# A change to a kernel

A Trainium2 kernel in Tile. Each change is traced through the code before it is run; then its result is given, and at the end why.

## The inputs

From the reference program:

~~~python
kernel_name = 'mk_gnn_preln_d2_gnn_r8_997d68'
~~~

The reference program's inputs, by name, type and shape:

~~~text
x: float32 [6250, 128]
src: int32 [100000]
dst: int32 [100000]
edge_attr_128: float32 [100000, 128]
L0_gnn_W1: float32 [2, 128, 128]
L0_gnn_b1: float32 [2, 128]
L0_gnn_gamma: float32 [2, 128]
L0_gnn_beta: float32 [2, 128]
L0_gnn_W2: float32 [2, 128, 128]
L0_gnn_b2: float32 [2, 128]
L1_gnn_w1a: float32 [128, 128]
L1_gnn_b1a: float32 [128]
L1_gnn_w1b: float32 [128, 128]
L1_gnn_b1b: float32 [128]
L1_gnn_eps1: float32 []
L1_gnn_w2a: float32 [128, 128]
L1_gnn_b2a: float32 [128]
L1_gnn_w2b: float32 [128, 128]
L1_gnn_b2b: float32 [128]
L1_gnn_eps2: float32 []
~~~

## The kernel

This version passes the check below. Parts that the changes do not touch are left out, as marked.

~~~python
from contextlib import ExitStack
import numpy as np
import concourse.bass as bass
import concourse.tile as tile
from concourse import mybir
from concourse._compat import with_exitstack
F32 = mybir.dt.float32
F16 = mybir.dt.float16
BF16 = mybir.dt.bfloat16
I32 = mybir.dt.int32
AF = mybir.ActivationFunctionType
ALU = mybir.AluOpType
AX = mybir.AxisListType
P = 128
D = 128
LN_EPS = 1e-5
BN_EPS = 1e-5
G = 8
W = 152
AHEAD = 3
BEHIND = 1
CB = 4
KG = 71
UE = 256
UT = UE // P
UG = P * G // UE
WP = 512
WC = WP // 2
WU = 30
QB = 7
RANKS = 9
class Plan:
    def __init__(self, n_nodes: int, n_edges: int):
        self.n_nodes, self.n_edges = n_nodes, n_edges
        self.windows, self.widths, self.halves, u, begins = [], [], [], 0, 0.0
        while u < UG * KG:
# ... lines 37 to 40 left out
            begins = max(begins, self.reach(u * UE, (u + k - 1) * UE, 2.5))
            self.halves.append((len(self.windows), 0, u, k))
            if k < n:
                self.halves.append((len(self.windows), 1, u + k, n - k))
            self.windows.append(u)
            self.widths.append(min(WP, 2 * int(np.ceil(self.reach(u * UE, (u + n) * UE) / 2))))
            u += n
        self.over = 2 * (int(begins + WU - WC) // 2 + 1)
    def reach(self, a: int, b: int, deviations: float = 4) -> float:
        nodes = self.n_nodes * ((b / self.n_edges) ** 2 - (a / self.n_edges) ** 2)
        return nodes * (1 + deviations / max(b - a, 1) ** 0.5) + (2 if deviations > 0 else -2)
    def below(self, e: int) -> int:
        q = e / self.n_edges
        return int(self.n_nodes * (q * q - 8 * q * (q * (1 - q) / self.n_edges) ** 0.5)) - 1
    def above(self, e: int) -> int:
        q = e / self.n_edges
        return int(self.n_nodes * (q * q + 8 * q * (q * (1 - q) / self.n_edges) ** 0.5)) + 2
    def unit(self, u: int) -> int:
        return min(WU, int(2 * np.ceil(self.reach(u * UE, (u + 1) * UE) / 2)))
    def group(self, s: int) -> int:
        b = min((s + 1) * P * G, self.n_edges)
        return min(W, int(8 * np.ceil(self.reach(s * P * G, b) / 8)))
def runs(widths):
    first = 0
    for i in range(1, len(widths) + 1):
        if i == len(widths) or widths[i] != widths[first]:
            yield first, i - first, widths[first]
            first = i
@with_exitstack
def gnn_kernel(ctx: ExitStack, tc: tile.TileContext, t: dict, out: bass.AP):
    nc = tc.nc
    x, src, dst, edge_attr = t["x"], t["src"], t["dst"], t["edge_attr_128"]
    N, E = x.shape[0], src.shape[0]
    NB = -(-N // P)
    NF = N // P
    assert 0 < N % (CB * P) < P
    GE = P * G
    NGF = E // GE
    RG = next(k for k in range(1, G + 1) if (E - NGF * GE) % k == 0 and (E - NGF * GE) <= k * P)
    RP = (E - NGF * GE) // RG
    assert RP > 0
    NG = NGF + 1
    assert NG <= P and KG < NGF
    NCH = -(-NB // CB)
    NX = N // P
    LX = max(q for q in range(1, 7) if NX % q == 0)
    NW = -(-N // W)
    NU, NUA = KG * UG, NG * UG
    NT = KG * G
    NQ = -(-NB // QB)
    assert NB == NQ * QB
    plan = Plan(N, E)
    windows, halves = plan.windows, plan.halves
# ... lines 94 to 96 left out
    WT = WC + plan.over
    CODES = NB * max(plan.unit(u) for u in range(NU))
    MID = CODES // 2
    const = ctx.enter_context(tc.tile_pool(name="const", bufs=1))
    big = ctx.enter_context(tc.tile_pool(name="big", bufs=1))
    dram = ctx.enter_context(tc.tile_pool(name="dram", bufs=1, space=bass.MemoryType.DRAM))
    ps_e = ctx.enter_context(tc.tile_pool(name="ps_e", bufs=2, space=bass.MemoryType.PSUM))
    ps_c = ctx.enter_context(tc.tile_pool(name="ps_c", bufs=1, space=bass.MemoryType.PSUM))
    psum = ctx.enter_context(ExitStack())
    ps_a = psum.enter_context(tc.tile_pool(name="ps_a", bufs=3, space=bass.MemoryType.PSUM))
    ps_n = psum.enter_context(tc.tile_pool(name="ps_n", bufs=1, space=bass.MemoryType.PSUM))
    gine_pools = ctx.enter_context(ExitStack())
    small = ctx.enter_context(tc.tile_pool(name="small", bufs=3))
    work = ctx.enter_context(tc.tile_pool(name="work", bufs=3))
    edge = gine_pools.enter_context(tc.tile_pool(name="edge", bufs=1))
    acc = big.tile([P, N + WC], F32)
    srcs = big.tile([P, NG * G], I32)
    dloc = big.tile([P, NG, G], F32)
    slo = big.tile([P, NT], F32)
    code = big.tile([P, NT], F32)
    brow = const.tile([1, NG], I32)
    hrow = const.tile([1, len(windows)], I32)
    urow = const.tile([1, NU], I32)
    wrow = const.tile([1, NG], I32)
    total = const.tile([1, 1], I32)
    tables = [dram.tile([N, D if i < 2 else 3 * D], F32 if i < 2 else BF16, name=f"table{i}")
              for i in range(4)]
    again = [tables[0]] + [dram.tile([N, D], F32, name=f"again{i}") for i in range(1, 4)]
    resid = dram.tile([N, D], F32, name="resid")
    counts = [dram.tile([P, NQ, QB, w], F16, name=f"counts{c}") for c, w in enumerate(plan.widths)]
    def chunks():
        for c in range(NCH):
            b0 = c * CB
            n0 = b0 * P
            yield c, b0, n0, min(CB * P, N - n0)
    def nodes_of(w):
        nb = w // P
        whole = [slice(j, (P - 1) * nb + j + 1, nb) for j in range(nb)]
        return whole + ([slice(nb * P, w)] if w % P else [])
    def rows_io(eng, view, tl, b0, w, store):
        n0, nb = b0 * P, w // P
        pairs = []
        if nb:
            pairs.append((view[n0 : n0 + nb * P].rearrange("(p b) d -> p b d", p=P), tl[:, :nb, :]))
        if w % P:
            pairs.append((view[n0 + nb * P : n0 + w], tl[: w % P, nb, :]))
        for d, s in pairs:
            eng.dma_start(d, s) if store else eng.dma_start(s, d)
    def load_nodes(view, b0, w):
        xs = work.tile([P, CB, D], F32, name="xs", bufs=5)
        if w % P:
            nc.vector.memset(xs[:, w // P, :], 0.0)
        rows_io(nc.sync, view, xs, b0, w, False)
        return xs
    def by_group(pool, v, name):
        a = pool.tile([NG, GE], I32, name=name)
        m = NGF // 32 * 32
        nc.vector.memset(a[m:], -1)
        nc.sync.dma_start(a[:m], v[: m * GE].rearrange("(g e) -> g e", e=GE))
        nc.sync.dma_start(a[m:NGF], v[m * GE : NGF * GE].rearrange("(g e) -> g e", e=GE))
        nc.sync.dma_start(a[NGF:, : E - NGF * GE], v[NGF * GE :].rearrange("(o e) -> o e", o=1))
        return a
    def of_last(v):
        return v[NGF * GE :].rearrange("(p j) -> p j", j=RG)
    def size(s):
        return (P, G) if s < NGF else (RP, RG)
    def in_order():
        return tc.manual_schedule(engines={
            mybir.EngineType.DVE, mybir.EngineType.PE, mybir.EngineType.Activation,
            mybir.EngineType.SP, mybir.EngineType.Pool})
# ... lines 167 to 169 left out
    pre = first.enter_context(tc.tile_pool(name="prep", bufs=1))
    def first_rows(v):
        return (v[: P * NX].rearrange("(p b) d -> p b d", p=P),
                v[P * NX :].rearrange("(p b) d -> p b d", b=1))
    x_rows, x_over = first_rows(x)
    table_rows, table_over = first_rows(tables[0])
    x_first = pre.tile([P, NX, D], F32)
    x_last = pre.tile([N - P * NX, 1, D], F32)
# ... lines 178 to 186 left out
    d_last = pre.tile([P, G], I32)
# ... lines 188 to 190 left out
    def reached(end, places, edges):
        return next((at for at in places if plan.below(at * edges) >= end), None)
# ... lines 193 to 195 left out
    diff = const.tile([P, P], I32)
    nc.gpsimd.iota(diff, pattern=[[1, P]], base=0, channel_multiplier=-1)
    ident = const.tile([P, P], F32)
    nc.vector.tensor_scalar(ident, diff, 0.0, None, op0=ALU.is_equal)
    ident16 = const.tile([P, P], F16)
    nc.vector.tensor_copy(ident16, ident)
    ident_b = const.tile([P, P], BF16)
    nc.vector.tensor_copy(ident_b, ident)
    iota = const.tile([P, W], F32)
    nc.gpsimd.iota(iota, pattern=[[1, W]], base=0, channel_multiplier=0,
                   allow_small_or_imprecise_dtypes=True)
    numbers = ps_c.tile([P, 2 * 512], F32)
    cols = numbers[:, 2 * 512 - W :]
    nc.vector.tensor_copy(cols, iota)
    more = const.tile([P, NW], F32)
    nc.gpsimd.iota(more, pattern=[[W, NW]], base=W, channel_multiplier=0,
                   allow_small_or_imprecise_dtypes=True)
    ones = const.tile([1, P], F32)
    nc.vector.memset(ones, 1.0)
    eps_ln = const.tile([P, 1], F32)
    nc.vector.memset(eps_ln, LN_EPS)
    eps_bn = const.tile([P, 1], F32)
    nc.vector.memset(eps_bn, BN_EPS)
    nc.gpsimd.memset(acc, 0.0)
    def bank_a():
        return ps_a.tile([P, 512], F32, name="pa")
    def bank_e():
        return ps_e.tile([P, 512], F32, name="pe")
    def bank_n():
        return ps_n.tile([P, 512], F32, name="pn")
    def norm(xs, then=None):
        n, nb = xs.shape[0], xs.shape[1]
        st = small.tile([P, 6, 6], F32, name="st")
        mv = small.tile([P, 6, 2], F32, name="mv")
# ... lines 230 to 233 left out
        rs = small.tile([P, 2, 6], F32, name="rs")
        nc.scalar.activation(rs[:n, 0, :nb], mv[:n, :nb, 1], AF.Sqrt, bias=eps_ln[:n], scale=1.0)
        def finish(to):
            nc.vector.reciprocal(rs[:n, 0, :nb], rs[:n, 0, :nb])
            nc.vector.scalar_tensor_tensor(rs[:n, 1, :nb], mv[:n, :nb, 0], -1.0, rs[:n, 0, :nb],
                                           op0=ALU.mult, op1=ALU.mult)
            for j in range(nb):
                bias, scale = rs[:n, 1, j : j + 1], rs[:n, 0, j : j + 1]
                if then is not None and j < (nb + 1) // 2:
                    nc.scalar.activation(to[:, j, :], xs[:, j, :], AF.Relu, bias=bias, scale=scale)
                else:
                    nc.gpsimd.tensor_scalar(to[:, j, :], xs[:, j, :], scale, bias, op0=ALU.mult,
                                            op1=ALU.add)
            if then is not None:
                if nb > 1:
                    late = to[:, (nb + 1) // 2 :]
                    nc.gpsimd.tensor_scalar_max(late, late, 0.0)
                then()
        return finish
    def product(bank, w_t, rhs, w):
        p = bank()
        nc.tensor.matmul(p[:, :w], w_t, rhs, start=True, stop=True)
        return p[:, :w]
    def rows_of(bank, z, w):
        pt = bank().rearrange("p (b d) -> p b d", d=D)
        for j, at_j in enumerate(nodes_of(w)):
            nc.tensor.transpose(pt[: min(P, w - j * P), j, :], z[:, at_j], ident)
        return pt
    def as_rows(bank, y, w_t, w):
        pt = bank().rearrange("p (b d) -> p b d", d=D)
        for j, at_j in enumerate(nodes_of(w)):
            nc.tensor.matmul(pt[: min(P, w - j * P), j, :], y[:, at_j], w_t, start=True, stop=True)
        return pt
    def parts_of(w):
        if w // P:
            yield P, slice(0, w // P)
        if w % P:
            yield w % P, slice(w // P, w // P + 1)
    def staged(*stages, over=None):
        steps = Steps(stages)
        for chunk in list(chunks()) if over is None else over:
            steps.begin(chunk)
            steps.step()
        steps.end()
    class Steps:
        def __init__(self, stages):
            self.stages, self.under_way, self.done = stages, [], set()
        def begin(self, chunk):
            if any(not at[1] for at in self.under_way):
                self.step()
            self.under_way.append([chunk, 0, None])
        def step(self):
            parts = []
            for at in self.under_way:
                stage = self.stages[at[1]]
                parts += [(rank, at, part) for rank, part in (
                    stage if isinstance(stage, tuple) else ((RANKS, stage),))]
                at[1] += 1
            for _, at, part in sorted(parts, key=lambda p: p[0]):
                at[2] = part(*at[0], at[2])
            self.done.update(at[0][0] for at in self.under_way if at[1] == len(self.stages))
            self.under_way = [at for at in self.under_way if at[1] < len(self.stages)]
        def end(self):
            while self.under_way:
                self.step()
    cols16 = numbers[:, : 2 * 512 - W].bitcast(F16)
    assert CODES <= cols16.shape[-1]
    row = const.tile([P, 1], F32)
    nc.gpsimd.iota(row, pattern=[[0, 1]], base=-MID, channel_multiplier=1,
                   allow_small_or_imprecise_dtypes=True)
    for b in range(0, CODES, P):
        n = min(P, CODES + CODES % 2 - b)
        blk = small.tile([P, P], F16, name="blk", bufs=2)
# ... lines 307 to 309 left out
    def transposed(f, j, step, n):
        p_t = bank_a()
        v = f[:n, j : j + (P - 1) * step + 1 : step]
        nc.tensor.transpose(p_t[:, :n], v, ident[:n, :n])
        return p_t[:, :n]
    sg = pre.tile([NG, GE], F32)
# ... lines 316 to 318 left out
    def norm_first(b, got):
        if b < NX:
            xs, to = x_first[:, b : b + LX], table_rows[:, b : b + LX]
        else:
            xs, to = x_last[:], table_over
        finish = norm(xs, lambda: nc.sync.dma_start(to, xs))
        return lambda: finish(xs)
    staged(norm_first, lambda b, finish: finish(), over=[(b,) for b in range(0, NX + 1, LX)])
    with tc.tile_pool(name="prep2", bufs=1) as pre2:
        dg = pre.tile([NG, GE], F32)
        nc.vector.tensor_copy(dg, di)
        high = pre2.tile([NG, GE], F32)
        nc.vector.tensor_scalar(high, dg, 0.0, 1.0e6, op0=ALU.is_lt, op1=ALU.mult)
        nc.vector.tensor_add(high, high, dg)
        ends = pre2.tile([NG, 3 + 2 * UG], F32)
# ... lines 334 to 338 left out
        steps = pre2.tile([NG, GE - 1], F32)
        nc.vector.tensor_tensor(steps, high[:, 1:], high[:, : GE - 1], ALU.subtract)
        nc.vector.tensor_reduce(ends[:, 2:3], steps, AX.X, ALU.min)
        span = pre2.tile([NG, 1], F32)
        nc.vector.tensor_tensor(span, ends[:, 1:2], ends[:, 0:1], ALU.subtract)
        reach = pre2.tile([NG, NW], F32)
        extra = pre2.tile([NG, 1], F32)
        nc.vector.tensor_scalar(reach, more[:NG, :], span, None, op0=ALU.is_le, op1=ALU.add,
                                accum_out=extra)
        def in_rows(cols, name):
            p_r = bank_e()
            for i, col in enumerate(cols):
                nc.tensor.matmul(p_r[:1, i * NG : (i + 1) * NG], col, ident[:NG, :NG],
                                 start=True, stop=True)
            r = pre2.tile([1, len(cols), NG], F32, name=name)
            nc.vector.tensor_copy(r.rearrange("o c g -> o (c g)"), p_r[:1, : len(cols) * NG])
            return r
        of_group = in_rows([ends[:, i : i + 1] for i in range(3)] + [extra], "of_group")
        lo_r = in_rows([lo[:, i : i + 1] for i in range(UG)], "lo_r")
        hi_r = in_rows([hi[:, i : i + 1] for i in range(UG)], "hi_r")
        lo_u = pre2.tile([1, NUA], F32)
        nc.vector.tensor_copy(lo_u.rearrange("o (g h) -> o g h", h=UG), lo_r.rearrange("o h g -> o g h"))
        hi_u = pre2.tile([1, NUA], F32)
# ... lines 362 to 365 left out
        room = pre2.tile([1, NUA], F32)
        diff_r = pre2.tile([1, NUA], F32)
        bad = pre2.tile([1, 10], F32)
        def worst(i, n):
            nc.vector.tensor_reduce(bad[:, i : i + 1], diff_r[:, :n], AX.X, ALU.max)
# ... lines 371 to 380 left out
        first_u = pre2.tile([1, NU], F32)
# ... lines 382 to 409 left out
        for i, (u, end) in enumerate(early):
            nc.vector.tensor_scalar(diff_r[:, i : i + 1], lo_u[:, u : u + 1], -1.0, float(end - 1),
                                    op0=ALU.mult, op1=ALU.add)
        nc.vector.tensor_scalar_add(diff_r[:, len(early) : len(early) + 1], hi_u[:, NU - 1 : NU],
                                    -float(gathered_from))
        worst(6, len(early) + 1)
        for s in range(NCH - 1 - BEHIND):
            u = UG * (s + 1) - 1
            nc.vector.tensor_scalar_add(diff_r[:, s : s + 1], hi_u[:, u : u + 1],
                                        -float(CB * P * (s + 1 + BEHIND)))
        worst(7, NCH - 1 - BEHIND)
        some = pre2.tile([1, 1], F32)
        nc.vector.tensor_reduce(some, bad, AX.X, ALU.max)
        nc.vector.tensor_scalar(total, some, 0.0, None, op0=ALU.is_ge)
        nc.vector.tensor_tensor(diff_r[:, :NU], lo_u[:, :NU], first_u, ALU.subtract)
        nc.vector.tensor_scalar(urow, diff_r[:, :NU], float(WT - WU), 0.0, op0=ALU.min, op1=ALU.max)
        def spread(r, n):
            p_b = bank_e()
            nc.tensor.matmul(p_b[:, :n], ones, r, start=True, stop=True)
            return p_b[:, :n]
        base_all = pre2.tile([P, NG], F32)
# ... lines 431 to 437 left out
        def by_tile(f, name):
            v = pre2.tile([P, KG, G], F32, name=name)
            for j in range(G):
                nc.vector.tensor_copy(v[:, :, j], transposed(f, j * P, 1, KG))
            return v
        s_t = by_tile(sg, "s_t").rearrange("p g j -> p (g j)")
        d_t = by_tile(dg, "d_t")
        whole_i = pre2.tile([P, NT], I32)
        def whole(v, bits, name):
            f = pre2.tile([P, NT], F32, name=name)
            nc.vector.tensor_copy(whole_i, v)
            nc.vector.tensor_scalar(whole_i, whole_i, bits, None, op0=ALU.arith_shift_right)
            nc.vector.tensor_copy(f, whole_i)
            return f
# ... lines 452 to 454 left out
        inside = pre2.tile([P, NT], F32)
        nc.vector.scalar_tensor_tensor(inside, chunk, -float(CB * P), s_t, op0=ALU.mult, op1=ALU.add)
        place = whole(inside, bits, "place")
        block = pre2.tile([P, NT], F32)
        nc.vector.scalar_tensor_tensor(block, place, -float(CB), inside, op0=ALU.mult, op1=ALU.add)
        in_last = pre2.tile([P, NT], F32)
        nc.vector.tensor_scalar(in_last, s_t, float((NCH - 1) * CB * P), None, op0=ALU.is_ge)
        nc.vector.tensor_tensor(inside, inside, place, ALU.subtract)
        nc.vector.tensor_tensor(inside, inside, in_last, ALU.mult)
# ... lines 464 to 478 left out
    vrows = const.tile([12, D], F32)
    at, r = {}, 0
    for name in vec_names:
        v = t[name]
        n = v.shape[0] if len(v.shape) == 2 else 1
        nc.sync.dma_start(vrows[r : r + n, :], v if n > 1 else v.rearrange("(l d) -> l d", l=1))
        at[name] = r
        r += n
    p_v = bank_a()
    nc.tensor.transpose(p_v[:, :12], vrows, ident[:12, :12])
    vcols = const.tile([P, 12], F32)
    nc.vector.tensor_copy(vcols, p_v[:, :12])
    def vec(name, layer=0):
        return vcols[:, at[name] + layer : at[name] + layer + 1]
    w0 = {}
    for name in ("L0_gnn_W1", "L0_gnn_W2"):
        w0[name] = const.tile([D, 2, D], F32, name=name)
        nc.sync.dma_start(w0[name], t[name].rearrange("l i o -> i l o"))
    w1 = {}
    with tc.tile_pool(name="raws", bufs=2) as raws:
        for name in ("w1a", "w1b", "w2a", "w2b"):
            raw = raws.tile([D, D], F32, name="wraw")
            nc.sync.dma_start(raw, t["L1_gnn_" + name])
            p_w = bank_a()
            nc.tensor.transpose(p_w[:, :D], raw, ident)
            w1[name] = const.tile([D, D], F32, name=name)
            nc.vector.tensor_copy(w1[name], p_w[:, :D])
    own = {}
    for name in ("eps1", "eps2"):
        e = t["L1_gnn_" + name]
        own[name] = const.tile([P, 1], F32, name=name)
        nc.sync.dma_start(own[name], bass.AP(tensor=e.tensor, offset=e.offset, ap=[[0, P], [1, 1]]))
        nc.vector.tensor_scalar_add(own[name], own[name], 1.0)
    bias_rows = {}
    for name, layer in (("L0_gnn_b2", 0), ("L1_gnn_b2b", 0)):
        b = t[name]
        bias_rows[name] = const.tile([P, 1, D], F32, name=f"rows_{name}")
        nc.sync.dma_start(bias_rows[name], bass.AP(tensor=b.tensor, offset=b.offset,
                                                   ap=[[0, P], [D, 1], [1, D]]))
    full_rows = edge_attr[: NGF * GE].rearrange("(g p j) d -> g p (j d)", p=P, j=G)
    rest_rows = edge_attr[NGF * GE :].rearrange("(p j) d -> p (j d)", j=RG)
    def load_rows(pool, g, bufs):
        rows = pool.tile([P, G, D], F32, name="rows", bufs=bufs)
        to = rows.rearrange("p g d -> p (g d)")
        if isinstance(g, int) and g == NGF:
            nc.sync.dma_start(to[:RP, : RG * D], rest_rows)
        elif isinstance(g, int):
            nc.sync.dma_start(to, full_rows[g])
        else:
            nc.sync.dma_start(to, full_rows[bass.ds(g, 1)].rearrange("o p f -> (o p) f"))
        return rows
    def in_parts(table):
        return table.shape[-1] == 3 * D
    def gather(pool, table, n, k, idx, bufs):
        width, kind = (3 * D, BF16) if in_parts(table) else (D, F32)
        g = pool.tile([P, G, width], kind, name="g", bufs=bufs)
        for j in range(k):
            nc.gpsimd.indirect_dma_start(
                out=g[:n, j, :], out_offset=None, in_=table,
                in_offset=bass.IndirectOffsetOnAxis(ap=idx[:n, j : j + 1], axis=0))
        return g
    def places(pool, table, dl, w):
        onehot = pool.tile([P, G, W], BF16 if in_parts(table) else F32, name="onehot",
                           bufs=3)[:, :, :w]
        nc.vector.tensor_tensor(onehot, cols[:, None, :w].to_broadcast([P, G, w]),
                                dl[:, :, None].to_broadcast([P, G, w]), ALU.is_equal)
        return onehot
    def additions(g, n, k, rows):
        return [lambda at=slice(j, min(j + 2, k)): nc.vector.tensor_add(
            g[:n, at], g[:n, at], rows[:n, at]) for j in range(0, k, 2)]
    def sums(g, n, k, onehot, adds, pool):
        if adds is not None:
            m = pool.tile([P, G, D], F32, name="m", bufs=1)
        half = (k // 2 + 1) // 2 * 2
        steps = [slice(0, k)] if k == G else [slice(0, half), slice(half, k)]
        pe = bank_e()[:, : onehot.shape[-1]]
        for at in steps:
            if adds is not None:
                while adds and 2 * (-(-k // 2) - len(adds)) < at.stop:
                    adds.pop(0)()
                nc.scalar.activation(m[:n, at], g[:n, at], AF.Relu)
            v = g if adds is None else m
            for j in range(at.start, at.stop):
                for f in range(0, v.shape[-1], D):
                    nc.tensor.matmul(pe, v[:n, j, f : f + D], onehot[:n, j, :], start=j + f == 0,
                                     stop=j == k - 1 and f == v.shape[-1] - D)
        return pe
    class Places:
        def __init__(self, row, most):
            self.row, self.most, self.got = row, most, {}
        def ready(self, s):
            if s not in self.got:
                e = min(s + 8, self.row.shape[-1])
                _, got = nc.values_load_multi_w_load_instructions(
                    self.row[0:1, s:e], engines=[mybir.EngineType.DVE], min_val=0, max_val=self.most,
                    skip_runtime_bounds_check_because="the row is clamped to these bounds on chip")
                self.got = dict(zip(range(s, e), got))
        def at(self, s, w):
            self.ready(s)
            return bass.ds(self.got[s], w)
    class Columns(Places):
        def __init__(self, bases, most=N):
            super().__init__(bases, most)
            self.late = []
        def add(self, s, sums):
            a = acc[:, self.at(s, sums.shape[-1])]
            nc.vector.tensor_add(a, a, sums)
        def later(self, s, sums, behind):
            self.late.append((s, sums))
            while len(self.late) > behind:
                self.add(*self.late.pop(0))
    class Counter:
        def __init__(self, pool, zero):
            self.pool, self.zero = pool, zero
            self.at = Places(urow, WT - WU)
            self.wins, self.late, self.chores = {}, [], []
            self.clear(0)
            self.some_chores(len(self.chores))
            self.clear(1)
        def clear(self, h):
            if h < len(halves):
                win = self.wins[h] = self.pool.tile([P, NB, WT], F16, name="win", bufs=2)
                flat = win.rearrange("p b w -> p (b w)").bitcast(F32)
                n = flat.shape[-1] // NQ
                for q in range(NQ):
                    self.chores.append(lambda v=flat[:, q * n : (q + 1) * n], n=n: nc.scalar.copy(
                        v, self.zero.to_broadcast([P, n])))
        def leave(self, h):
            cols = half_cols[h]
            stored = counts[halves[h][0]][:, :, :, cols]
            v = self.wins[h].rearrange("p (q b) w -> p q b w", b=QB)[:, :, :, : cols.stop - cols.start]
            carried = h + 1 < len(halves) and halves[h + 1][1]
            if carried:
                over, to = self.wins[h][:, :, WC:], self.wins[h + 1][:, :, : plan.over]
            def chore(q):
                nc.sync.dma_start(stored[:, q], v[:, q])
                if carried:
                    b = slice(q * QB, (q + 1) * QB)
                    nc.vector.tensor_add(to[:, b], to[:, b], over[:, b])
            self.chores += [lambda q=q: chore(q) for q in range(NQ)]
        def flush(self):
            while self.late:
                u, b, n, w, pa = self.late.pop(0)
                v = self.wins[half_of[u]][:, b : b + n, self.at.at(u, w)]
                nc.vector.tensor_add(v, v, pa[:, : n * w].rearrange("p (b w) -> p b w", w=w))
        def count(self, u, between):
            w = plan.unit(u)
            width = NB * w
            los, ats = [], []
            for j in range(UT):
                col = u * UT + j
                lo_j = self.pool.tile([P, P], F16, name="lo_j", bufs=2 * UT)
                nc.vector.tensor_scalar(lo_j, cols16[:, MID : MID + P], slo[:, col : col + 1], None,
                                        op0=ALU.is_equal)
                at_j = self.pool.tile([P, CODES], F16, name="at_j", bufs=2 * UT)
                nc.vector.tensor_scalar(at_j[:, :width], cols16[:, :width], code[:, col : col + 1],
                                        None, op0=ALU.is_equal)
                los.append(lo_j)
                ats.append(at_j)
                between()
            self.at.ready(max(u - 1, 0))
            self.flush()
            most = 512 // w
            per = -(-NB // -(-NB // most))
            for b in range(0, NB, per):
                n = min(per, NB - b)
                pa = bank_a()
                for j in range(UT):
                    nc.tensor.matmul(pa[:, : n * w], los[j], ats[j][:, b * w : (b + n) * w],
                                     start=j == 0, stop=j == UT - 1)
                self.late.append((u, b, n, w, pa))
            h = half_of[u]
            _, _, a, n = halves[h]
            if u == a and h:
                self.leave(h - 1)
            turn = a + 2 * n // 3
            if u == turn and h:
                self.clear(h + 1)
            left = (turn if h and u < turn else a + n) - u
            self.some_chores(-(-len(self.chores) // left))
        def some_chores(self, n=2):
            for _ in range(min(n, len(self.chores))):
                self.chores.pop(0)()
        def end(self):
            self.flush()
            self.leave(len(halves) - 1)
    def own_terms(table, scale):
        for c, b0, n0, w in chunks():
            own_rows(load_nodes(table, b0, w), n0, w, scale)
    def own_rows(h, n0, w, scale):
        pt = bank_n()
        for j, at_j in enumerate(nodes_of(w)):
            n = min(P, w - j * P)
            nc.tensor.transpose(pt[:, at_j], h[:n, j, :], ident[:n, :n])
        nc.scalar.activation(acc[:, n0 : n0 + w], pt[:, :w], AF.Copy, scale=scale)
    def of_parts(xp, b, w, scale, to):
        pt = bank_e()
        for j, at_j in enumerate(nodes_of(w)):
            n = min(P, w - j * P)
            for i in range(3):
                nc.tensor.matmul(pt[:, at_j], xp[:, b + j, i * D : (i + 1) * D], ident_b[:, :n],
                                 start=i == 0, stop=i == 2)
        nc.scalar.activation(to, pt[:, :w], AF.Copy, scale=scale)
    def batch_norm(l):
        st = small.tile([P, NCH, 6], F32, name="bst")
        def first(c, b0, n0, w, got):
            p = product(bank_n, w0["L0_gnn_W1"][:, l, :], acc[:, n0 : n0 + w], w)
            nc.vector.bn_stats(st[:, c, :], p)
            nc.scalar.copy(acc[:, n0 : n0 + w], p)
        def end():
            mv = small.tile([P, 2], F32, name="bmv")
            nc.vector.bn_aggr(mv, st.rearrange("p c s -> p (c s)"))
            bn = small.tile([P, 5], F32, name="bn")
            nc.scalar.activation(bn[:, 0:1], mv[:, 1:2], AF.Sqrt, bias=eps_bn, scale=1.0)
            nc.vector.reciprocal(bn[:, 1:2], bn[:, 0:1])
            nc.vector.tensor_mul(bn[:, 2:3], bn[:, 1:2], vec("L0_gnn_gamma", l))
            nc.vector.tensor_add(bn[:, 3:4], mv[:, 0:1], vec("L0_gnn_b1", l))
            nc.vector.tensor_tensor(bn[:, 3:4], vec("L0_gnn_b1", l), bn[:, 3:4], ALU.subtract)
            nc.vector.tensor_mul(bn[:, 4:5], bn[:, 3:4], bn[:, 2:3])
            nc.vector.tensor_add(bn[:, 4:5], bn[:, 4:5], vec("L0_gnn_beta", l))
            return bn[:, 2:3], bn[:, 4:5]
        return (first,), end
    def store_rows(table, pt, b0, w):
        h = work.tile([P, CB, D], F32, name="h")
        for n, b in parts_of(w):
            nc.vector.tensor_copy(h[:n, b, :], pt[:n, b, :])
        rows_io(nc.sync, table, h, b0, w, True)
    def add_rows(xs, pt, w):
        for n, b in parts_of(w):
            nc.vector.tensor_add(xs[:n, b, :], xs[:n, b, :], pt[:n, b, :])
    loaded, ahead = {}, []
    def load_ahead(view):
        while ahead and len(loaded) < 4:
            k, b, _, n = ahead.pop(0)
            loaded[k] = load_nodes(view, b, n)
    def gine_nodes(l, scale, bias):
        def scaled(c, b0, n0, w, got):
            y = work.tile([P, CB * P], F32, name="y", bufs=2)
            nc.scalar.activation(y[:, :w], acc[:, n0 : n0 + w], AF.Relu, bias=bias, scale=scale)
            return y
        def second(c, b0, n0, w, y):
            return product(bank_e, w0["L0_gnn_W2"][:, l, :], y[:, :w], w)
        def features(c, b0, n0, w, p):
            z = acc[:, n0 : n0 + w]
            if l:
                z = work.tile([P, CB * P], F32, name="z", bufs=2)[:, :w]
            nc.scalar.activation(z, p, AF.Relu, bias=vec("L0_gnn_b2", l))
            return z
        def rows(c, b0, n0, w, z):
            return rows_of(bank_n, z, w)
        return scaled, second, features, rows
    def gine_rows(table, scaled):
        def product_rows(c, b0, n0, w, y):
            return as_rows(bank_e, y, w0["L0_gnn_W2"][:, 0, :], w)
        def biased(c, b0, n0, w, pt):
            h = work.tile([P, CB, D], F32, name="h")
            for n, b in parts_of(w):
                k = b.stop - b.start
                nc.vector.tensor_tensor(h[:n, b, :], pt[:n, b, :],
                                        bias_rows["L0_gnn_b2"][:n].to_broadcast([n, k, D]), ALU.add)
            return h
        def stored(c, b0, n0, w, h):
            nb = -(-w // P)
            half = (nb + 1) // 2
            if w % P:
                n = w % P
                nc.scalar.activation(h[:n, nb - 1, :], h[:n, nb - 1, :], AF.Relu)
                if nb > 1:
                    nc.gpsimd.tensor_scalar_max(h[:, : nb - 1], h[:, : nb - 1], 0.0)
            else:
                nc.scalar.activation(h[:, :half], h[:, :half], AF.Relu)
                nc.gpsimd.tensor_scalar_max(h[:, half:nb], h[:, half:nb], 0.0)
            rows_io(nc.sync, table, h, b0, w, True)
        return scaled, product_rows, biased, stored
    def parts_stages(xp, table):
        def part(b0, n, b, i):
            return xp[:n, b0 + b.start : b0 + b.stop, i * D : (i + 1) * D]
        def high(c, b0, n0, w, h):
            for n, b in parts_of(w):
                nc.scalar.activation(part(b0, n, b, 0), h[:n, b, :], AF.Relu)
            return h
        def below_high(c, b0, n0, w, h):
            for n, b in parts_of(w):
                nc.vector.scalar_tensor_tensor(h[:n, b, :], h[:n, b, :], 0.0, part(b0, n, b, 0),
                                               op0=ALU.max, op1=ALU.subtract)
            return h
        def middle(c, b0, n0, w, h):
            for n, b in parts_of(w):
                nc.scalar.copy(part(b0, n, b, 1), h[:n, b, :])
            return h
        def low(c, b0, n0, w, h):
            for n, b in parts_of(w):
                nc.vector.tensor_tensor(part(b0, n, b, 2), h[:n, b, :], part(b0, n, b, 1),
                                        ALU.subtract)
            rows_io(nc.sync, table, xp[:, b0 : b0 - (-w // P)], b0, w, True)
        return ((1, high), (7, below_high)), ((0, middle), (6, low))
    def fetch(c, b0, n0, w):
        if c not in loaded:
            loaded[c] = load_nodes(resid, b0, w)
    def gin_nodes(l):
        k = str(l + 1)
        def hidden(c, b0, n0, w, got):
            if l:
                fetch(c, b0, n0, w)
                xs = loaded[c]
                for n, b in parts_of(w):
                    bias = bias_rows["L1_gnn_b2b"][:n].to_broadcast([n, b.stop - b.start, D])
                    nc.vector.tensor_tensor(xs[:n, b, :], xs[:n, b, :], bias, ALU.add)
            p = product(bank_n, w1[f"w{k}a"], acc[:, n0 : n0 + w], w)
            y = work.tile([P, CB * P], F32, name="y", bufs=2)
            nc.scalar.activation(y[:, :w], p, AF.Relu, bias=vec(f"L1_gnn_b{k}a"))
            return y
        def second(c, b0, n0, w, y):
            p = product(bank_n, w1[f"w{k}b"], y[:, :w], w)
            z = work.tile([P, CB * P], F32, name="z", bufs=2)[:, :w]
            nc.scalar.activation(z, p, AF.Relu, bias=vec(f"L1_gnn_b{k}b"))
            nc.vector.tensor_scalar(acc[:, n0 : n0 + w], z, own["eps2"], None, op0=ALU.mult)
            return z
        def result(c, b0, n0, w, y):
            xs = loaded.pop(c)
            pt = as_rows(bank_n, y, w1["w2b"], w)
            add_rows(xs, pt, w)
            rows_io(nc.sync, out, xs, b0, w, True)
        return (hidden, result) if l else (hidden, second)
    gine = gine_pools.enter_context(tc.tile_pool(name="gine", bufs=1))
    zero = gine.tile([P, 1], F32)
    nc.vector.memset(zero, 0.0)
    counter = Counter(gine, zero)
    ahead[:] = chunks()
    load_ahead(tables[0])
    def own_term(c, b0, n0, w, got):
        own_rows(loaded.pop(c), n0, w, 1.0)
        load_ahead(tables[0])
    rows, own_later, own_stages = {}, list(chunks()), [own_term]
    cost = np.cumsum([0] + [plan.unit(u) + 3 for u in range(NU)])
    half = min((a for _, _, a, _ in halves), key=lambda a: abs(2 * cost[a] - cost[NU]))
    for l in range(2):
        first_stages, end = batch_norm(l)
        steps, rest = Steps(first_stages), list(chunks())
        cs = Columns(brow)
        u, first_u, last_u = (0, 0, half) if l == 0 else (half, half, NU)
        for s in range(NG):
            for r in range(l * NG + s, min(l * NG + s + AHEAD + 1, 2 * NG)):
                if r not in rows:
                    rows[r] = load_rows(gine, r % NG, AHEAD + 2)
            g = gather(edge, tables[l], *size(s), srcs[:, s * G : (s + 1) * G], 6)
            onehot = places(edge, tables[l], dloc[:, s, :], plan.group(s))
            adds = additions(g, *size(s), rows.pop(l * NG + s))
            between = lambda: adds and adds.pop(0)()
            between()
            while u < last_u and (cost[u] - cost[first_u]) * (NG - 6) < (s + 1) * (
                    cost[last_u] - cost[first_u]):
                counter.count(u, between)
                u += 1
                if u == NU:
                    counter.end()
            if u == NU:
                counter.some_chores()
            if own_later:
                got = None
                for stage in own_stages:
                    got = stage(*own_later[0], got)
                own_later.pop(0)
            cs.ready(max(s - BEHIND, 0))
            cs.later(s, sums(g, *size(s), onehot, adds, edge), BEHIND)
            rows[l * NG + s] = None
            steps.step()
            ready = gine_ends[rest[0][2] + rest[0][3]]
            if ready is not None and ready <= s + 1 - BEHIND:
                steps.begin(rest.pop(0))
            if l == 0 and s == AHEAD:
                unplanned = nc.values_load(total[0:1, 0:1], min_val=0, max_val=1)
        if l:
            ahead[:] = chunks()
            load_ahead(x)
        while cs.late:
            cs.add(*cs.late.pop(0))
        for chunk in rest:
            steps.begin(chunk)
            steps.step()
        steps.end()
        if l == 0:
            own_stages = gine_nodes(0, *end())[:3]
            staged(*gine_rows(tables[1], own_stages[0]))
            own_later = list(chunks())
    gine_pools.close()
    psum.close()
    ps_a = psum.enter_context(tc.tile_pool(name="ps_p", bufs=2, space=bass.MemoryType.PSUM))
    ps_n = psum.enter_context(tc.tile_pool(name="ps_m", bufs=2, space=bass.MemoryType.PSUM))
    gin_pool = ExitStack()
    gin = gin_pool.enter_context(tc.tile_pool(name="gin", bufs=1))
    xps = [gin.tile([P, NB, 3 * D], BF16, name=f"xp{l}") for l in range(2)]
    two = min(2, len(windows))
    order = [(c, q) for q in range(NQ) for c in range(two)]
    order += [(c, q) for c in range(two, len(windows)) for q in range(NQ)]
    queue, tiles = [(l, c, q) for l in range(2) for c, q in order], {}
    class Products:
        def __init__(self, l):
            self.l, self.done, self.blocks = l, 0, 0
            self.banks, self.at = {}, Columns(hrow, N - WC)
        def load(self):
            for k in queue[self.l * len(order) + self.done :][:3]:
                if k not in tiles:
                    _, c, q = k
                    flat = gin.tile([P, QB * WP], F16, name="piece", bufs=4)
                    flat = flat[:, : QB * plan.widths[c]]
                    nc.scalar.dma_start(flat, counts[c][:, q].rearrange("p b w -> p (b w)"))
                    tiles[k] = flat.rearrange("p (b w) -> p b w", b=QB)
        def ready(self, chunks_done):
            if self.done == len(order):
                return False
            q = order[self.done][1]
            return all(b // CB in chunks_done for b in range(q * QB, (q + 1) * QB))
        def piece(self):
            self.half()
            self.whole()
        def whole(self):
            if self.blocks:
                self.half()
        def half(self):
            c, q = order[self.done]
            if not self.blocks:
                self.load()
                if q == 0:
                    self.banks[c] = bank_a()[:, : plan.widths[c]]
            v, pa, xp = tiles[self.l, c, q], self.banks[c], xps[self.l]
            last = QB if self.blocks else QB // 2
            for b in range(self.blocks, last):
                for i in range(3):
                    nc.tensor.matmul(pa, xp[:, q * QB + b, i * D : (i + 1) * D], v[:, b, :],
                                     start=q + b + i == 0,
                                     stop=q == NQ - 1 and b == QB - 1 and i == 2)
            self.blocks = last % QB
            if self.blocks:
                return
            tiles[self.l, c, q] = None
            if q == NQ - 1:
                self.at.ready(c)
                self.at.add(c, pa)
            self.done += 1
        def counted(self):
            c = self.done // NQ if self.done >= two * NQ else 0
            return windows[c] if c < len(windows) else NU
    def normalized(c, b0, n0, w, pt):
        xs = loaded.pop(c)
        add_rows(xs, pt, w)
        rows_io(nc.sync, resid, xs, b0, w, True)
        return norm(xs[:, : -(-w // P)])
    def scaled_rows(c, b0, n0, w, finish):
        h = work.tile([P, CB, D], F32, name="h")
        finish(h[:, : -(-w // P)])
        load_ahead(x)
        return h
    nc.vector.memset(xps[0][:, NB - 1], 0.0)
    products = [Products(l) for l in range(2)]
    products[0].load()
    scaled, second, features, rows_made = gine_nodes(1, *end())
    steps = Steps((((3, scaled), (9, second)), ((2, features), (8, rows_made)), ((4, normalized),),
                   ((5, scaled_rows),), *parts_stages(xps[0], tables[2])))
    left = list(chunks())
    while left or steps.under_way:
        if left:
            steps.begin(left.pop(0))
        behind = set(steps.done)
        steps.step()
        if products[0].ready(behind):
            products[0].half()
    products[0].whole()
    nc.vector.memset(xps[1][:, NB - 1], 0.0)
    own_later = list(chunks())
    for l in range(2):
        stages = gin_nodes(l)
        if l == 0:
            def high_part(c, b0, n0, w, z):
                pt, xp = rows_of(bank_n, z, w), xps[1]
                h = work.tile([P, CB, D], F32, name="h")
                for n, b in parts_of(w):
                    to = xp[:n, b0 + b.start : b0 + b.stop, :D]
                    nc.scalar.copy(to, pt[:n, b, :])
                    nc.vector.tensor_tensor(h[:n, b, :], pt[:n, b, :], to, ALU.subtract)
                return h
            stages = (*stages, high_part, parts_stages(xps[1], tables[3])[1])
        made, steps, rest, cs = products[l], Steps(stages), list(chunks()), Columns(brow)
        def pieces_to(n):
            while made.done < min(n, len(order)):
                made.piece()
                for _ in range(5):
                    if own_later:
                        _, b0, n0, w = own_later.pop(0)
                        of_parts(xps[0], b0, w, own["eps1"], acc[:, n0 : n0 + w])
        def begin_nodes(s):
            u = made.counted()
            for chunk in rest:
                counted, gathered = (d[chunk[2] + chunk[3]] for d in (counted_ends, gine_ends))
                by_counts = counted is not None and u >= counted
                by_groups = gathered is not None and s >= gathered and (
                    u == NU or chunk[2] >= gathered_from)
                if by_counts or by_groups:
                    rest.remove(chunk)
                    steps.begin(chunk)
                    if l:
                        fetch(*chunk)
                    return
        start = made.done
        for s in range(KG, NG):
            g = gather(gin, tables[2 + l], *size(s), srcs[:, s * G : (s + 1) * G], 4)
            onehot = places(gin, tables[2 + l], dloc[:, s, :], plan.group(s))
            pieces_to(start + max(3, -(-(s - KG + 1) * (len(order) - start) // (NG - KG - 2))))
            cs.ready(max(s - BEHIND, KG))
            cs.later(s, sums(g, *size(s), onehot, None, gin), BEHIND)
            steps.step()
            begin_nodes(s + 1 - BEHIND)
            if l and s == NG - 2:
                for chunk in rest[: 4 - len(loaded)]:
                    fetch(*chunk)
        while cs.late:
            cs.add(*cs.late.pop(0))
        if l == 0:
            made.load()
        for chunk in rest:
            steps.begin(chunk)
            steps.step()
        steps.end()
    gin_pool.close()
    fast.close()
    def general():
        with tc.tile_pool(name="general", bufs=1) as pool:
            for l in range(4):
                table, scale = again[l], 1.0 if l < 2 else own[f"eps{l - 1}"]
                own_terms(table, scale)
                with tc.For_i(0, NGF) as g:
                    of_windows(pool, table, g, *size(0), l < 2)
                of_windows(pool, table, NGF, *size(NGF), l < 2)
                def to_table(c, b0, n0, w, pt):
                    store_rows(again[l + 1], pt, b0, w)
                if l < 2:
                    stages, end = batch_norm(l)
                    staged(*stages)
                    stages = gine_nodes(l, *end())
                    if l == 0:
                        staged(*gine_rows(again[1], stages[0]))
                    else:
                        def to_layer_norm(c, b0, n0, w, pt):
                            xs = load_nodes(x, b0, w)
                            add_rows(xs, pt, w)
                            rows_io(nc.sync, resid, xs, b0, w, True)
                            h = work.tile([P, CB, D], F32, name="h")
                            nb = -(-w // P)
                            norm(xs[:, :nb])(h[:, :nb])
                            nc.vector.tensor_scalar_max(h[:, :nb], h[:, :nb], 0.0)
                            rows_io(nc.sync, again[2], h, b0, w, True)
                        staged(*stages, to_layer_norm)
                elif l == 2:
                    staged(*gin_nodes(0), lambda c, b0, n0, w, z: rows_of(bank_n, z, w), to_table)
                else:
                    staged(*gin_nodes(1))
    def of_windows(pool, table, g, n, e, with_rows):
        col = g * G
        idx = small.tile([P, G], I32, name="idx")
        dl = small.tile([P, G], F32, name="dl")
        if isinstance(g, int):
            nc.vector.tensor_copy(idx, srcs[:, col : col + G])
            nc.vector.tensor_scalar_add(dl, dloc[:, g, :], float(W))
            at_g = slice(g, g + 1)
        else:
            nc.vector.tensor_copy(idx, srcs[:, bass.ds(col, G)])
            nc.vector.tensor_scalar_add(
                dl, dloc.rearrange("p g j -> p (g j)")[:, bass.ds(col, G)], float(W))
            at_g = bass.ds(g, 1)
        k = nc.values_load(wrow[0:1, at_g], min_val=1, max_val=NW)
        b = nc.values_load(brow[0:1, at_g], engines=[mybir.EngineType.DVE],
                           min_val=0, max_val=N)
        with tc.For_i(0, k) as i:
            nc.vector.tensor_scalar_add(dl, dl, -float(W))
            g_t = gather(pool, table, n, e, idx, 2)
            rows = load_rows(pool, g, 2) if with_rows else None
            adds = additions(g_t, n, e, rows) if with_rows else None
            pe = sums(g_t, n, e, places(pool, table, dl, W), adds, pool)
            at_c = nc.s_assert_within(b + i * W, min_val=0, max_val=N)
            a = acc[:, bass.ds(at_c, W)]
            nc.vector.tensor_add(a, a, pe)
    with tc.If(unplanned > 0):
        general()
_INS = ["x", "src", "dst", "edge_attr_128",
        "L0_gnn_W1", "L0_gnn_b1", "L0_gnn_gamma", "L0_gnn_beta", "L0_gnn_W2", "L0_gnn_b2",
        "L1_gnn_w1a", "L1_gnn_b1a", "L1_gnn_w1b", "L1_gnn_b1b", "L1_gnn_eps1",
        "L1_gnn_w2a", "L1_gnn_b2a", "L1_gnn_w2b", "L1_gnn_b2b", "L1_gnn_eps2"]
def kernel(**inputs):
    import concourse.bacc as bacc
    from concourse.bass_utils import run_bass_kernel_spmd
    nc = bacc.Bacc("TRN2", target_bir_lowering=False, num_devices=1)
    arrays, args = {}, {}
    for name in _INS:
        a = np.asarray(inputs[name])
        a = np.ascontiguousarray(a.reshape(1) if a.ndim == 0 else a)
        arrays[f"in_{name}"] = a
        args[name] = nc.dram_tensor(f"in_{name}", a.shape, mybir.dt.from_np(a.dtype),
                                    kind="ExternalInput").ap()
    out = nc.dram_tensor("out", arrays["in_x"].shape, F32, kind="ExternalOutput").ap()
    with tile.TileContext(nc) as tc:
        gnn_kernel(tc, args, out)
    r = run_bass_kernel_spmd(nc, [arrays], core_ids=[0])
    return r.results[0]["out"]
~~~

## The check

Each version is built for the chip and then run in the instruction-level simulator with its race detector on. The run must end, and the outputs must be finite and agree with the reference within bounds. A version can fail by a data race, a semaphore race, a deadlock, NaN or inf, wrong values, a read of memory that it has not written, or a refusal by the build. The simulator fills memory that was never written with NaN and refuses most reads of bytes that still belong to an earlier tile. Tile gives a tile its slot at its first write; tiles of one tag take their slots in the order in which the code first writes them, while other ready work may be reordered; a deadlock over slots is found when the kernel is built. The race detector takes semaphore waits and drains, with what follows from them, as order. Queue order serves between TensorE's matmuls and transposes, except in the row-tile case below; on another engine it does not order a compute instruction's write after an earlier compute instruction's read, whatever the distance. It also counts as data races, when nothing orders them, two engines on one PSUM bank and 32-partition quadrant, reads included; two matmuls from different row tiles of one tiling mode into one bank and quadrant; and two Pool instructions in which different Q7 cores both read or both write the same 16 partitions, the cores being counted from each operand's start partition. A wait on an engine's compute instruction covers its earlier compute instructions. Most reads of SBUF or PSUM bytes last written under another tensor's name are refused, padding included.

## Change 1, to the kernel above

~~~diff
--- before.py
+++ after.py
@@ -682,7 +682,8 @@
     def batch_norm(l):
         st = small.tile([P, NCH, 6], F32, name="bst")
         def first(c, b0, n0, w, got):
-            p = product(bank_n, w0["L0_gnn_W1"][:, l, :], acc[:, n0 : n0 + w], w)
+            p = product(bank_a if c == NCH - 1 else bank_n, w0["L0_gnn_W1"][:, l, :],
+                        acc[:, n0 : n0 + w], w)
             nc.vector.bn_stats(st[:, c, :], p)
             nc.scalar.copy(acc[:, n0 : n0 + w], p)
         def end():
@@ -929,14 +930,15 @@
         finish(h[:, : -(-w // P)])
         load_ahead(x)
         return h
-    nc.vector.memset(xps[0][:, NB - 1], 0.0)
     products = [Products(l) for l in range(2)]
-    products[0].load()
     scaled, second, features, rows_made = gine_nodes(1, *end())
     steps = Steps((((3, scaled), (9, second)), ((2, features), (8, rows_made)), ((4, normalized),),
                    ((5, scaled_rows),), *parts_stages(xps[0], tables[2])))
     left = list(chunks())
     while left or steps.under_way:
+        if len(left) == NCH - 1:
+            nc.vector.memset(xps[0][:, NB - 1], 0.0)
+            products[0].load()
         if left:
             steps.begin(left.pop(0))
         behind = set(steps.done)
~~~

### Trace

1. Hunks in order.
 - Hunk 1: in `batch_norm.first`, the product of chunk `NCH - 1` goes to `bank_a` (pool `ps_a`, tag `pa`, 3 slots) instead of `bank_n` (`ps_n`, 1 slot). It affects both fast layers and the general path.
 - Hunk 2a: the memset of `xps[0][:, NB - 1]` and `products[0].load()` leave the place before `gine_nodes(1, *end())`.
 - Hunk 2b: both return inside the while loop under `len(left) == NCH - 1`.

2. Sizes. `NB == NQ * QB` and `0 < N % 512 < 128` give NB a multiple of 7 and 1 mod 4: 21, 49, 77. `CODES <= 1744` with units up to 30 excludes 77. With 21 blocks, `KG < NGF` would need more than 27 edges per node, at odds with W = 152 and WU = 30. So NB = 49, NCH = 13. W = 152 fits E near 16 N, for example N = 6250, E = 100000: NGF = 97, NG = 98, NU = 284. Here unit(283) has reach about 31, capped to 30, which agrees with WU. These sizes are inferred here; N and E are printed under the inputs.

3. Hunk 2, loop by hand. Trip 1: left = 13, the test against 12 is false, chunk 0 begins and steps; `behind` is empty, so `ready` is false. Trip 2: left = 12, the memset and load run. Trip 3: left = 11, false. The pair runs exactly once. Does anything read before it? Piece q = 0 needs chunks 0 and 1 in `done`, after six stages, so no matmul comes earlier. Block 48 belongs to chunk 12, whose parts are written long after trip 2. The memset therefore precedes them and cannot erase them. Padding partitions keep their zeros. Closed by those indices.

4. The loads. `load` takes three keys, under tag `piece` with 4 slots, and writes each by `nc.scalar.dma_start`. The three tiles keep their order; `half` would call `load` anyway. The counts in DRAM were stored by `leave`, whose last chores run through `some_chores` before the gine pools close. The move changes no source. This hunk closes.

5. Hunk 1, legality. The product is at most 127 columns of fp32 in one bank, `start=True, stop=True`. VectorE `bn_stats` and ScalarE copy read it as they read `pn`. In the general path `ps_a` is the rebound two-slot pool and no holder is pending. Operands are legal; the open matter is who holds the `pa` slots.

6. Who holds `pa`? `count` flushes the earlier unit, then does `pa = bank_a()` per block range and `self.late.append((u, b, n, w, pa))`. The only reader is the `nc.vector.tensor_add` in `flush`, called by the next `count` or by `end`. After unit u, all its banks stay held until unit u + 1.

7. State at the end of l = 0. `last_u = half`, and the condition with `NG - 6` finishes the units near s = 91. `counter.end()` runs only at `u == NU`, so unit `half - 1` is still in `late`. No flush stands between there and `counter.count(half, ...)` in l = 1.

8. How many banks? Unit reach is about 0.1024 u + 2.05, cost per unit about 0.1024 u + 6. The total is about 5830, and the midpoint falls near u = 187. Halves there span 256 nodes at about 15 nodes per unit, some 16 units, so the start nearest the midpoint lies roughly in 179 to 195. Unit 187 has reach 21.2, w = 22: `most = 23`, ceil(49 / 23) = 3, `per = 17`, ranges b = 0, 17, 34. Three banks. Width 20 would give two, but that needs u below about 176. All three `pa` slots are thus expected to be held.

9. Now chunk 12 of l = 0. It begins after the group loop, or late within it, and calls `bank_a()`: a fourth live `pa` tile. Its first write needs the slot of the b = 0 tile, released only after that tile's flush add. That add is written after this chunk's `bn_stats`, after `end()` and after the first operations of l = 1 on VectorE. Under `in_order()`, VectorE keeps the code's order: `bn_stats` waits for the matmul, the matmul for the slot, the slot for an add queued behind `bn_stats`. That is a cycle. Could the scheduler lift the add? `in_order` names DVE among its engines; the line entering it is omitted, but `fast.close()` before `general()` fits its use over this region.

10. Other layer: in l = 1, `counter.end()` flushes when u reaches NU, before chunk 12, so `bank_a` finds a free slot there. Only l = 0 has the cycle. For race, both readers of the new bank depend on its matmul, and the slot release orders the earlier readers.

11. Weighing: hunk 2 holds. Hunk 1 asks for a fourth `pa` tile while three await a later flush. The forecast is a slot deadlock found at build; the remaining doubt is whether unit `half - 1` holds two banks or three, and the omitted schedule entry.

Verdict before the run: it deadlocks (chance of passing: 9 in 100).

### Result

The version deadlocked.

~~~text
DeadlockException: Deadlock detected!
Tile pa_8876 (needed by I-8877, InstMatmult from kernel.py::255) is waiting for a slot of tag 'pa' (without tag= or offset=, a tile's tag is its name) of pool 'ps_a' (bufs=3); all of that tag's slots are held by pa_8577, pa_8580, pa_8583.
If the tiles on a line above must be live at the same time, raise bufs= for their tag or give some of them another tag.
  line 1080, in kernel: with tile.TileContext(nc) as tc:
~~~

## Trying a fix

Steps 6 to 9 found this fault. The slots held by pa_8577, pa_8580 and pa_8583 fit step 8's three ranges of unit `half - 1`; pa_8876, needed by I-8877, is step 9's fourth tile. The repair must flush that unit before chunk `NCH - 1` takes its bank.

~~~diff
--- before.py
+++ after.py
@@ -853,4 +853,5 @@
             ahead[:] = chunks()
             load_ahead(x)
+        counter.flush()
         while cs.late:
             cs.add(*cs.late.pop(0))
~~~

The flush puts the three adds on VectorE ahead of the last chunk's `bn_stats`, so the slots clear without waiting on it. In layer 1 `late` is already empty after `end()`. `count(half)` then finds nothing to flush and the window's `leave` still follows the adds. `at` may load `urow` values once earlier, which adds no held tile. The moved memset and loads could still hide a second fault, but their order holds, so a pass is likely. Chance of passing: 88 in 100.

The patched version passed the check.

The pass confirms that flushing before the remaining chunks frees the slots; it was not run on a chip, and hunk 2 was not tested alone. The patch cures the fault and gives up only the adds' wait into layer 1. "must flush that unit" is too strong: layer 0's product could stay on `bank_n`, at the cost of that part of the change. By the code's order, a flush once `u` reaches `last_u` would also serve; neither alternative was run. The patch also needs the last chunk of layer 0 to begin after the group loop; that depends on `gine_ends`, whose lines are not printed, and the pass agrees with it.

## Why change 1 failed

A tile's slot comes free only after its last access, here a read, so where a tag's slots are all held, the deferred read that frees the needed slot has to be written, on an in-order queue, before any instruction of that queue that waits, directly or through another engine, for the further tile. The rule follows from Tile's slot handling and the code's order on VectorE. Before the change `bank_n` protected these lines: nothing asked for a `pa` bank between the last `count` of layer 0 and the next flush.

On a chip. The build stops while the instructions are being ordered, so no program exists and nothing reaches a chip.

The trace in hindsight. The forecast was right, and steps 6 to 9 decide it. The recount agrees: 512 // 22 = 23, ceil(49 / 23) = 3, `per` = 17; width 20 gives 25 and two banks. Step 2 inferred N and E, step 8 rested on unprinted half boundaries, and step 9 on the unprinted entry into `in_order()`. The message settles the doubt between two and three held banks; that the scheduler did not lift the adds follows from the failure. Hunk 2, closed in steps 3 and 4, stays in the patched version, which passes as a whole.

To carry over. When a tile is moved to another tag, count the tiles of that tag still waiting in a deferred list at that point, especially at a layer change. Where they fill its slots, check that the read that frees the needed slot is written before any instruction of its queue that waits for the new tile.
